# A change to a kernel

A Trainium2 kernel in raw Bass. Each change is traced through the code before it is run; then its result is given, and at the end why.

## The inputs

The reference program's inputs, by name, type and shape:

~~~text
x: float32 [128, 64, 256]
cond_2048: float32 [128, 512]
itok_S_0_1023: int32 [64]
mask_BxS_ik0: int32 [128, 64]
L0_cond_norm_scale: float32 [256]
L0_cond_norm_bias: float32 [256]
L0_cond_Wq: float32 [256, 256]
L0_cond_bq: float32 [256]
L0_cond_Wk: float32 [256, 256]
L0_cond_bk: float32 [256]
L0_cond_Wv: float32 [256, 256]
L0_cond_bv: float32 [256]
L0_cond_film_emb_W: float32 [512, 512]
L0_cond_film_emb_b: float32 [512]
L0_cond_film_norm_scale: float32 [256]
L0_cond_film_norm_bias: float32 [256]
L0_cond_film_out_W: float32 [256, 256]
L0_cond_film_out_b: float32 [256]
L1_cond_W_ada: float32 [512, 768]
L1_cond_b_ada: float32 [768]
L1_cond_gamma: float32 [256]
L1_cond_beta: float32 [256]
L1_cond_W_in: float32 [256, 1024]
L1_cond_conv_w: float32 [512, 1, 4]
L1_cond_conv_b: float32 [512]
L1_cond_W_xp: float32 [512, 96]
L1_cond_W_dt: float32 [64, 512]
L1_cond_b_dt: float32 [512]
L1_cond_A_log: float32 [512, 16]
L1_cond_D_param: float32 [512]
L1_cond_W_out: float32 [512, 256]
~~~

## The kernel

This version passes the check below. Parts that the changes do not touch are left out, as marked.

~~~python
from contextlib import ExitStack
import concourse.bass as bass
from concourse import mybir
ALU = mybir.AluOpType
ACT = mybir.ActivationFunctionType
AX = mybir.AxisListType
F32 = mybir.dt.float32
I32 = mybir.dt.int32
P = 128
BATCH, STEPS, D = 128, 64, 256
COND = 512
HEADS = 16
DH = D // HEADS
FB = D // P
TILES = BATCH * STEPS // P
SEQS = P // STEPS
DI, DS, DTR, TAPS = 512, 16, 64, 4
CB = DI // P
KC = COND // P
T = 4
CHUNKS = STEPS // T
TOK = T * P
ITEMS = DS * T
PAIR = 2 * T
DECAY_BANKS = 3
ON_VECTOR = (2, 5, 8, 11)
EPS = 1e-5
XRING = 4
def build(nc, x, cond, itok, mask, norm_scale, norm_bias, Wq, bq, Wk, bk, Wv, bv,
          film_W, film_b, film_norm_scale, film_norm_bias, film_out_W, film_out_b,
          W_ada, b_ada, gamma, beta, W_in, conv_w, conv_b, W_xp, W_dt, b_dt, A_log, D_param, W_out, out):
    x_tok = x.rearrange("b t f -> (b t) f")
    mask_flat = mask.rearrange("b t -> (b t)")
    resid = nc.dram_tensor("resid", (BATCH * STEPS, D), F32, kind="Internal").ap()
    normed = nc.dram_tensor("normed", (BATCH * STEPS, D), F32, kind="Internal").ap()
    ssm_out = nc.dram_tensor("ssm_out", (BATCH, STEPS, D), F32, kind="Internal").ap()
    resid_seq = resid.rearrange("(b t) f -> b t f", t=STEPS)
    normed_seq = normed.rearrange("(b t) f -> b t f", t=STEPS)
    with ExitStack() as ctx:
        def sem(name):
            return ctx.enter_context(nc.semaphore(name))
        def sb(name, shape, stack=ctx, dt=F32):
            return stack.enter_context(nc.sbuf_tensor(name, shape, dt))
        ident = sb("ident", [P, P])
        ones_row = sb("ones_row", [1, P])
        order = sb("order", [1, STEPS], dt=I32)
# ... lines 47 to 110 left out
        ssm_mem = ExitStack()
# ... lines 112 to 114 left out
        xs = sb("xs", [P, CB, TOK], ssm_mem)
        tmp = sb("tmp", [P, CB, TOK], ssm_mem)
        dtrT = sb("dtrT", [DTR, TOK], ssm_mem)
        bc = sb("bc", [P, 2, T, 2 * DS], ssm_mem)
        dtT = sb("dtT", [P, 2, CB, TOK], ssm_mem)
        dtx = sb("dtx", [P, 2, T, DI], ssm_mem)
        zs = sb("zs", [P, T, DI], ssm_mem)
        decay = sb("decay", [P, 4, CB, TOK], ssm_mem)
        c_diag = sb("c_diag", [P, 4, T, P], ssm_mem)
        state = sb("state", [P, DS, DI], ssm_mem)
        fresh = sb("fresh", [P, 2, 2, DI], ssm_mem)
        gT = sb("gT", [P, 2, CB, P], ssm_mem)
        part = sb("part", [P, T, DI], ssm_mem)
        yo = sb("yo", [P, 2, 2, D], ssm_mem)
        ssm_mem.close()
        end_mem = ExitStack()
        fin_r = sb("fin_r", [P, 2, 8, D], end_mem)
        fin_y = sb("fin_y", [P, 2, 8, D], end_mem)
        end_mem.close()
        bank = [ctx.enter_context(nc.psum_tensor(f"bank{i}", [P, 512], F32)) for i in range(8)]
        b_xT, b_qvp, b_kT, b_kq, b_at, b_y, b_ynT, b_fo_ps = bank
        y_bank = bank[0:4]
        dec_bank = bank[4:7]
        side = bank[7]
        s_x = [sem(f"x_loaded{i}") for i in range(XRING)]
        s_mk = [sem(f"mask_row_loaded{i}") for i in range(2)]
        s_cols = sem("columns_loaded")
# ... lines 142 to 156 left out
        S = {n: sem(n) for n in names}
# ... lines 158 to 160 left out
        def apart(eng):
            eng.sem_inc(s_apart, 1)
        def later(eng, s, tile, need=1):
            eng.wait_ge(s, tile + need)
        def reuse(eng, s, tile, slots):
            if not isinstance(tile, int) or tile >= slots:
                eng.wait_ge(s, tile + (1 - slots))
        def attention_iterations(eng, iteration):
            for j in range(4):
                iteration(j, j, [s for s in range(5) if j - s >= 0])
            with eng.Fori(4, TILES - 3, 4) as j0:
                for u in range(4):
                    iteration(j0 + u, u, [0, 1, 2, 3, 4])
            for j in range(TILES, TILES + 4):
                iteration(j, j % 4, [s for s in range(5) if j - s < TILES])
# ... lines 176 to 182 left out
        s_xtanh, s_xs = sem("x_tanh"), sem("xs_ready")
        s_ztanh, s_zs = sem("z_tanh"), sem("zs_ready")
        s_softexp, s_dt = sem("softplus_steps"), sem("dt_ready")
        s_dtxT = sem("dt_times_x")
        s_decay = sem("decay_ready")
        s_turned = sem("decay_turned")
        s_kept = sem("state_decayed")
        s_state = sem("state_updated")
        s_read = sem("state_read_out")
        s_part = sem("state_read_by_vector")
        s_cdiag = sem("c_diag_ready")
        s_skip = sem("skip_term_added")
        s_gated = sem("y_gated")
        s_summed = sem("y_shares_summed")
        s_yo = sem("y_rows_ready")
        s_y_out = [sem(f"y_rows_stored{i}") for i in range(2)]
        s_prep = sem("mamba_constants")
        s_prep_a = sem("mamba_constants_scalar")
        s_fin_r = [sem(f"final_resid_loaded{i}") for i in range(2)]
        s_fin_y = [sem(f"final_y_loaded{i}") for i in range(2)]
        s_sum = sem("final_sum")
        s_out = sem("out_stored")
        JOBS = ("turn0 turn1 out0 turn2 turn3 out1 z0 z1 z2 z3 "
                "h0 h1 u0 u1 u2 u3 dtr dt0 dt1 dt2 dt3 bc x0 x1 x2 x3").split()
        POSTS, ZS = 6, 4
        SLOTS = dict(zip(JOBS, ((1,), (2,), (3, 4, 5), (8,), (9,), (10, 11, 12), (15, 16), (17, 18), (19, 20), (21, 22),
                                (23,), (24,), (25, 26), (27, 28), (29, 30), (31, 32), (43, 44, 45, 46),
                                (48,), (49,), (50,), (51,), (52, 53, 54, 55), (60,), (61,), (62,), (63,))))
        TAP_SLOT = 28
        TAP_ORDER = [(m, w - m) for w in range(CB + TAPS - 2) for m in range(CB) if 0 <= w - m < TAPS - 1]
        def product(c, job):
            n = JOBS.index(job)
            if isinstance(c, int) and c == -1:
                return n - POSTS - ZS
            if isinstance(c, int) and c == CHUNKS:
                return len(JOBS) * (CHUNKS - 1) + (len(JOBS) - POSTS) + n
            return c * len(JOBS) + (len(JOBS) - POSTS - ZS - POSTS) + n
        def filled(eng, c, job):
            eng.wait_ge(s_side_filled, product(c, job) + 1)
        def moved(eng, c, job):
            eng.wait_ge(s_side_moved, product(c, job) + 1)
        def side_free(eng, c, job):
            n = product(c, job)
            if not isinstance(n, int) or n > 0:
                eng.wait_ge(s_side_moved, n)
        def reached(eng, s, value):
            if not isinstance(value, int) or value > 0:
                eng.wait_ge(s, value)
        def mamba_bodies(eng, body):
            body(-1, 1, False, False, True)
            body(0, 0, False, True, True)
            with eng.Fori(1, CHUNKS - 2, 2) as c0:
                for u in range(2):
                    body(c0 + u, (1 + u) % 2, True, True, True)
            body(CHUNKS - 1, 1, True, True, False)
            body(CHUNKS, 0, True, False, False)
        def item_of(i):
            pair, w = i // PAIR, i % PAIR
            return 2 * pair + w % 2, w // 2
        ON_TENSOR = [n for n in range(DS) if n not in ON_VECTOR]
        def reads_before(n, t, owners):
            i = n // 2 * PAIR + 2 * t + n % 2
            return sum(item_of(k)[0] in owners for k in range(i))
        def read_out(eng, c, n, t):
            owners, s = (ON_VECTOR, s_part) if n in ON_VECTOR else (ON_TENSOR, s_read)
            reached(eng, s, c * len(owners) * T + reads_before(n, t, owners) + 1)
        def attention_over(eng):
            for q in range(2):
                eng.wait_ge(s_x1_out[q], 16 * TILES // 2 + 16)
                eng.wait_ge(s_xh_out[q], 16 * TILES // 2 + 16)
        FIN = 8
        def mamba_sync(sp):
            attention_over(sp)
            sp.wait_ge(s_step, 5)
            def gather(c):
                for t in range(T):
                    row = sp.value_load(order[0:1, bass.ds(c * T + t, 1)], min_val=0, max_val=STEPS - 1)
                    sp.dma_start(xg[:, t:t + 1, :], normed_seq[:, bass.ds(row, 1), :]).then_inc(s_xg, 16)
            gather(0)
            def body(c, par, post, scan, pre):
                if post:
                    for q in range(2):
                        sp.wait_ge(s_yo, (c - 1) * 2 + q + 1)
                        apart(sp)
                        sp.dma_start(ssm_out[:, bass.ds((c - 1) * T + 2 * q, 2), :], yo[:, q, :, :])\
                            .then_inc(s_y_out[q], 16)
                if pre and not (isinstance(c, int) and c + 2 >= CHUNKS):
                    filled(sp, c, "h1")
                    apart(sp)
                    gather(c + 2)
            body(-1, 1, False, False, True)
            body(0, 0, False, True, True)
            with sp.Fori(1, CHUNKS - 4, 2) as c0:
                for u in range(2):
                    body(c0 + u, (1 + u) % 2, True, True, True)
            for c in range(CHUNKS - 3, CHUNKS + 1):
                body(c, c % 2, True, c < CHUNKS, c < CHUNKS - 1)
            for q in range(2):
                sp.wait_ge(s_y_out[q], 16 * CHUNKS + 16)
            def group(g, p):
                for t in range(FIN):
                    row = sp.value_load(order[0:1, bass.ds(g * FIN + t, 1)], min_val=0, max_val=STEPS - 1)
                    sp.dma_start(fin_y[:, p, t:t + 1, :], ssm_out[:, bass.ds(row, 1), :]).then_inc(s_fin_y[p], 16)
                sp.dma_start(fin_r[:, p, :, :], resid_seq[:, bass.ds(g * FIN, FIN), :]).then_inc(s_fin_r[p], 16)
            def store(g, p):
                sp.wait_ge(s_sum, g + 1)
                sp.dma_start(out[:, bass.ds(g * FIN, FIN), :], fin_r[:, p, :, :]).then_inc(s_out, 16)
            group(0, 0)
            for g in range(STEPS // FIN):
                if g + 1 < STEPS // FIN:
                    if g >= 1:
                        sp.wait_ge(s_out, 16 * g)
                    group(g + 1, (g + 1) % 2)
                store(g, g % 2)
            sp.wait_ge(s_out, 16 * (STEPS // FIN))
        def mamba_gpsimd(gp):
            attention_over(gp)
            gp.memset(raw[:, :, 0:(TAPS - 1) * P], 0.0).then_inc(s_carried, 1)
            def make_diag(c, par, n):
                if n >= 4:
                    if n - 4 in ON_TENSOR:
                        read_out(gp, c, n - 4, T - 1)
                elif not (isinstance(c, int) and c == 0):
                    read_out(gp, c - 1, n + DS - 4, T - 1)
                if n == 0:
                    moved(gp, c - 1, "bc")
                gp.tensor_tensor(c_diag[:, n % 4, :, :], ident[:, None, :].to_broadcast([P, T, P]),
                                 bc[:, par, :, DS + n:DS + n + 1].to_broadcast([P, T, P]), ALU.mult)\
                    .then_inc(s_cdiag, 1)
            def body(c, par, post, scan, pre):
                for pair in range(DS // 2):
                    for k in range(2):
                        if pair < DS // 2 - 1 and scan and 2 * pair + 2 + k in ON_TENSOR:
                            make_diag(c, par, 2 * pair + 2 + k)
                    if pre and pair == 1:
                        gp.wait_ge(s_xg, (c + 2) * 16 * T)
                        gp.tensor_tensor(xg[:, :, :], xg[:, :, :], mod_scale[:, None, :].to_broadcast([P, T, D]),
                                         ALU.mult).then_inc(s_modulated, 1)
                        gp.wait_ge(s_modulated, (c + 1) * 2 + 1)
                        gp.tensor_tensor(xg[:, :, :], xg[:, :, :], mod_shift[:, None, :].to_broadcast([P, T, D]),
                                         ALU.add).then_inc(s_modulated, 1)
                        if not (isinstance(c, int) and c == -1):
                            gp.wait_ge(s_tap, (c + 1) * 3 * CB)
                            apart(gp)
                            gp.tensor_copy(raw[:, :, 0:(TAPS - 1) * P], raw[:, :, TOK:TOK + (TAPS - 1) * P])\
                                .then_inc(s_carried, 1)
                    if pre and pair == 7:
                        gp.wait_ge(s_dt, (c + 2) * CB)
                        gp.wait_ge(s_xs, (c + 2) * CB)
                        gp.tensor_tensor(tmp[:, :, :], dtT[:, 1 - par, :, :], xs[:, :, :], ALU.mult)\
                            .then_inc(s_dtxT, 1)
                    if pre and pair == DS // 2 - 1:
                        for k in range(2):
                            make_diag(c + 1, 1 - par, k)
            mamba_bodies(gp, body)
        def mamba_tensor(pe):
            attention_over(pe)
            pe.wait_ge(s_prep, 1)
            def turn_decay(c, i):
                n, t = item_of(i)
                pe.wait_ge(s_decay, c * ITEMS + n * CB + CB)
                before = {0: -1, 1: -3, 2: -2}.get(i, i - DECAY_BANKS)
                reached(pe, s_state, c * ITEMS + before + 1)
                for m in range(CB):
                    mm = pe.transpose(dec_bank[i % DECAY_BANKS][:, m * P:(m + 1) * P],
                                      decay[:, n % 4, m, t * P:(t + 1) * P], ident[:, :])
                mm.then_inc(s_turned, 1)
            def read_state(c, i):
                n, t = item_of(i)
                pe.wait_ge(s_state, c * ITEMS + i + 1)
                pe.wait_ge(s_cdiag, c * len(ON_TENSOR) + ON_TENSOR.index(n) + 1)
                h = state[:, n, :] if t == T - 1 else fresh[:, n % 2, t % 2, :]
                pe.matmul(y_bank[t][:, :], c_diag[:, n % 4, t, :], h, start=False, stop=(n == DS - 1),
                          skip_group_check=True).then_inc(s_read, 1)
            def skip_term(c, t):
                if t == 0:
                    pe.wait_ge(s_xs, (c + 1) * CB)
                reached(pe, s_summed, (c - 1) * T + t + 1)
                for m in range(CB):
                    mm = pe.matmul(y_bank[t][:, m * P:(m + 1) * P], xs[:, m, t * P:(t + 1) * P], d_diag[:, m, :],
                                   start=(m == 0), stop=False, skip_group_check=True)
                mm.then_inc(s_skip, 1)
            def fill(c, par, job, piece):
                pieces = len(SLOTS[job])
                if piece == 0:
                    side_free(pe, c, job)
                kind, k = (job[:-1], int(job[-1])) if job[-1].isdigit() else (job, 0)
                if kind == "turn":
                    pe.wait_ge(s_gated, (c - 1) * T + k + 1)
                    for m in range(CB):
                        mm = pe.transpose(side[:, m * P:(m + 1) * P], zs[:, k, m * P:(m + 1) * P], ident[:, :])
# ... lines 374 to 408 left out
                if piece == pieces - 1:
                    mm.then_inc(s_side_filled, 1)
            def body(c, par, post, scan, pre):
                for i in range(ITEMS):
                    if i + 2 < ITEMS:
                        if scan:
                            turn_decay(c, i + 2)
                    elif pre:
                        turn_decay(c + 1, i + 2 - ITEMS)
                    if scan and i in (1, 3, 5, 7):
                        skip_term(c, i // 2)
                    for n, job in enumerate(JOBS):
                        if i in SLOTS[job] and (post if n < POSTS else scan if n < POSTS + ZS else pre):
                            fill(c, par, job, SLOTS[job].index(i))
                    if scan and i >= 2 and item_of(i - 2)[0] in ON_TENSOR:
                        read_state(c, i - 2)
                if scan:
                    read_state(c, ITEMS - 2)
                    read_state(c, ITEMS - 1)
            mamba_bodies(pe, body)
        def mamba_scalar(act):
# ... lines 430 to 432 left out
            act.wait_ge(s_prep, 1)
            def make_decay(c, par, n, m):
                reached(act, s_turned, c * ITEMS + (n // 2 - 2) * PAIR + PAIR - 1 + n % 2)
                if n == 0:
                    act.wait_ge(s_dt, c * CB + m + 1)
                act.activation(decay[:, n % 4, m, :], dtT[:, par, m, :], ACT.Exp, scale=decay_rate[:, m, n:n + 1])\
                    .then_inc(s_decay, 1)
            def move(c, par, job):
                filled(act, c, job)
                kind, k = (job[:-1], int(job[-1])) if job[-1].isdigit() else (job, 0)
# ... lines 443 to 462 left out
                elif kind == "dt":
                    ins = act.activation(dtT[:, 1 - par, k, :], side[:, :], ACT.Identity, bias=dt_bias[:, k:k + 1])
                elif kind == "x":
                    ins = act.activation(dtx[:, 1 - par, k, :], side[:, :], ACT.Copy)
                ins.then_inc(s_side_moved, 1)
                if kind == "u":
                    moved(act, c, job)
                    if k == 0:
                        reached(act, s_skip, (c + 1) * T)
                    act.activation(xs[:, k, :], raw[:, k, (TAPS - 1) * P:], ACT.Identity,
                                   scale=taps[:, k, TAPS - 1:TAPS], bias=conv_bias[:, k:k + 1]).then_inc(s_tap0, 1)
            flat = tmp[:, :, :].rearrange("p a b -> p (a b)")
            def body(c, par, post, scan, pre):
                for i in range(ITEMS):
                    n, m = 2 * (i // PAIR + 1) + (i % PAIR) // CB, i % CB
                    if n < DS:
                        if scan:
                            make_decay(c, par, n, m)
                    elif pre:
                        make_decay(c + 1, 1 - par, n - DS, m)
                    for k, job in enumerate(JOBS):
                        if min(SLOTS[job][-1] + 1, ITEMS - 1) == i and job[:3] != "out" and \
                                (post if k < POSTS else scan if k < POSTS + ZS else pre):
                            move(c, par, job)
                    if scan and i == 24:
                        moved(act, c, "z3")
                        act.activation(flat, zs[:, :, :].rearrange("p a b -> p (a b)"), ACT.Tanh, scale=0.5)\
                            .then_inc(s_ztanh, 1)
                    if pre and i in [TAP_SLOT + 6 + 2 * m for m in range(CB)]:
                        m = (i - TAP_SLOT - 6) // 2
                        act.wait_ge(s_tap, (c + 1) * len(TAP_ORDER) + TAP_ORDER.index((m, TAPS - 2)) + 1)
                        if m == 0:
                            reached(act, s_zs, (c + 1) * T)
                        act.activation(tmp[:, m, :], xs[:, m, :], ACT.Tanh, scale=0.5).then_inc(s_xtanh, 1)
                    if pre and i == 53:
                        v = dtT[:, 1 - par, :, :].rearrange("p a b -> p (a b)")
                        moved(act, c, "dt3")
                        act.wait_ge(s_xs, (c + 2) * CB)
                        act.activation(flat, v, ACT.Abs).then_inc(s_softexp, 1)
                        act.wait_ge(s_softexp, (c + 1) * 3 + 1)
                        act.activation(flat, flat, ACT.Exp, scale=-1.0).then_inc(s_softexp, 1)
                        act.wait_ge(s_softexp, (c + 1) * 3 + 2)
                        act.activation(flat, flat, ACT.Ln, bias=1.0).then_inc(s_softexp, 1)
            mamba_bodies(act, body)
        def mamba_vector(ve):
            attention_over(ve)
            ve.wait_ge(s_ssm_w, 16 * 6)
            ve.tensor_scalar(w_xp[:, :, 0:DTR], w_xp[:, :, 0:DTR], 0.5, None, ALU.mult).then_inc(s_step, 1)
            ve.tensor_scalar(w_xp[:, :, DTR:DTR + DS], w_xp[:, :, DTR:DTR + DS], 0.25, None, ALU.mult)\
                .then_inc(s_step, 1)
            ve.tensor_scalar(w_xp[:, :, DTR + DS:], w_xp[:, :, DTR + DS:], 0.5, None, ALU.mult).then_inc(s_step, 1)
            for m in range(CB):
                ve.tensor_scalar(d_diag[:, m, :], ident[:, :], d_col[:, m:m + 1], 0.5, ALU.mult, ALU.mult)\
                    .then_inc(s_step, 1)
            ve.wait_ge(s_prep_a, 1)
            ve.tensor_scalar(decay_rate[:, :, :], decay_rate[:, :, :], -1.0, None, ALU.mult).then_inc(s_step, 1)
            ve.memset(state[:, :, :], 0.0).then_inc(s_step, 1)
            ve.wait_ge(s_step, 19 + 9)
            ve.sem_inc(s_prep, 1)
            def keep_state(c, i):
                n, t = item_of(i)
                h = state[:, n, :] if t == 0 else fresh[:, n % 2, (t - 1) % 2, :]
                ve.wait_ge(s_turned, c * ITEMS + i + 1)
                reached(ve, s_state, c * ITEMS + i - 1)
                ve.tensor_tensor(dec_bank[i % DECAY_BANKS][:, :], dec_bank[i % DECAY_BANKS][:, :], h, ALU.mult)\
                    .then_inc(s_kept, 1)
            def feed_state(c, par, i):
                n, t = item_of(i)
                h = state[:, n, :] if t == T - 1 else fresh[:, n % 2, t % 2, :]
                if i < PAIR and i % 2 == 0:
                    moved(ve, c - 1, f"x{t}")
                ve.wait_ge(s_kept, c * ITEMS + i + 1)
                if t == 2:
                    read_out(ve, c, n, 0)
                elif t < 2 and n >= 2:
                    read_out(ve, c, n - 2, 2 - t)
                elif t < 2 and not (isinstance(c, int) and c == 0):
                    read_out(ve, c - 1, n + DS - 2, 2 - t)
                ve.scalar_tensor_tensor(h, dtx[:, par, t, :], bc[:, par, t, n:n + 1], dec_bank[i % DECAY_BANKS][:, :],
                                        ALU.mult, ALU.add).then_inc(s_state, 1)
            def read_part(c, par, i):
                n, t = item_of(i)
                h = state[:, n, :] if t == T - 1 else fresh[:, n % 2, t % 2, :]
                coef = bc[:, par, t, DS + n:DS + n + 1]
                ve.wait_ge(s_state, c * ITEMS + i + 1)
                if n == ON_VECTOR[0]:
                    ins = ve.tensor_scalar(part[:, t, :], h, coef, None, ALU.mult)
                else:
                    ve.wait_ge(s_part, c * len(ON_VECTOR) * T + reads_before(n, t, ON_VECTOR) - T + 1)
                    ins = ve.scalar_tensor_tensor(part[:, t, :], h, coef, part[:, t, :], ALU.mult, ALU.add)
                ins.then_inc(s_part, 1)
            def rows(c, q):
                filled(ve, c, f"out{q}")
                ve.wait_ge(s_y_out[q], c * 16)
                ve.tensor_tensor(yo[:, q, :, :], side[:, :].rearrange("p (a b) -> p a b", b=D),
                                 mod_gate[:, None, :].to_broadcast([P, 2, D]), ALU.mult).then_inc(s_side_moved, 1)
                moved(ve, c, f"out{q}")
                ve.sem_inc(s_yo, 1)
            def body(c, par, post, scan, pre):
                if post:
                    ve.wait_ge(s_read, c * len(ON_TENSOR) * T)
                    ve.wait_ge(s_part, c * len(ON_VECTOR) * T)
                    ve.wait_ge(s_zs, c * T)
                for i in range(0, ITEMS, 2):
                    if post and i < 2 * T:
                        t = i // 2
                        ve.tensor_tensor(part[:, t, :], y_bank[t][:, :], part[:, t, :], ALU.add).then_inc(s_summed, 1)
                    if scan:
                        keep_state(c, i)
                        keep_state(c, i + 1)
                    if post and i < 2 * T:
                        ve.wait_ge(s_summed, (c - 1) * T + t + 1)
                        ve.tensor_tensor(zs[:, t, :], part[:, t, :], zs[:, t, :], ALU.mult).then_inc(s_gated, 1)
                    if scan:
                        feed_state(c, par, i)
                        feed_state(c, par, i + 1)
                        for k in (i - 2, i - 1):
                            if k >= 0 and item_of(k)[0] in ON_VECTOR:
                                read_part(c, par, k)
                    if post and i == 6:
                        rows(c, 0)
                    if post and i == 14:
                        rows(c, 1)
                    if scan and 26 <= i < 26 + 2 * T:
                        t = (i - 26) // 2
                        ve.wait_ge(s_ztanh, c + 1)
                        ve.scalar_tensor_tensor(zs[:, t, :], tmp[:, t, :], 1.0, zs[:, t, :], ALU.add, ALU.mult)\
                            .then_inc(s_zs, 1)
                    for at, (m, k) in enumerate(TAP_ORDER):
                        if pre and i == TAP_SLOT + 2 * (m + k):
                            ve.wait_ge(s_tap0, (c + 1) * CB + m + 1)
                            if k:
                                ve.wait_ge(s_tap, (c + 1) * len(TAP_ORDER) + TAP_ORDER.index((m, k - 1)) + 1)
                            ve.scalar_tensor_tensor(xs[:, m, :], raw[:, m, k * P:k * P + TOK], taps[:, m, k:k + 1],
                                                    xs[:, m, :], ALU.mult, ALU.add).then_inc(s_tap, 1)
                    if pre and TAP_SLOT + 8 <= i < TAP_SLOT + 8 + 2 * CB:
                        m = (i - TAP_SLOT - 8) // 2
                        ve.wait_ge(s_xtanh, (c + 1) * CB + m + 1)
                        ve.scalar_tensor_tensor(xs[:, m, :], tmp[:, m, :], 1.0, xs[:, m, :], ALU.add, ALU.mult)\
                            .then_inc(s_xs, 1)
                    if pre and i == 54:
                        ve.wait_ge(s_softexp, (c + 2) * 3)
                        for m in range(CB):
                            v = dtT[:, 1 - par, m, :]
                            ve.scalar_tensor_tensor(v, v, 0.0, tmp[:, m, :], ALU.max, ALU.add).then_inc(s_dt, 1)
            mamba_bodies(ve, body)
            for g in range(STEPS // FIN):
                p = g % 2
                ve.wait_ge(s_fin_r[p], 16 * (g // 2 + 1))
                ve.wait_ge(s_fin_y[p], 16 * FIN * (g // 2 + 1))
                ve.tensor_tensor(fin_r[:, p, :, :], fin_r[:, p, :, :], fin_y[:, p, :, :], ALU.add).then_inc(s_sum, 1)
        @block.sync
        def _(sp):
            with nc.allow_non_contiguous_dma(reason="short per-feature vectors"):
                for dst, src in ((ns_col, norm_scale), (nb_col, norm_bias), (bk_col, bk),
                                 (fns_col, film_norm_scale), (fnb_col, film_norm_bias), (fb_col, film_b),
                                 (conv_bias, conv_b), (dt_bias, b_dt), (d_col, D_param)):
                    sp.dma_start(dst, src.rearrange("(c p) -> p c", p=P)).then_inc(s_cols, 16)
            sp.dma_start(cond_s[:, :], cond).then_inc(s_cond, 16)
            sp.dma_start(film_w[:, :, :], film_W.rearrange("(c p) n -> p c n", p=P)).then_inc(s_cond, 16)
            sp.dma_start(ada_w[:, :, :], W_ada.rearrange("(c p) n -> p c n", p=P)).then_inc(s_cond, 16)
            sp.dma_start(b_mod[:, :], b_ada.rearrange("(a n) -> a n", a=1)).then_inc(s_cond, 16)
            sp.dma_start(gamma_bc[:, :], gamma.rearrange("(a n) -> a n", a=1).to_broadcast([P, D])).then_inc(s_cond, 16)
            sp.dma_start(beta_bc[:, :], beta.rearrange("(a n) -> a n", a=1).to_broadcast([P, D])).then_inc(s_cond, 16)
            sp.dma_start(mask_i[:, :], mask_flat.rearrange("(k p) -> k p", p=P)).then_inc(s_cond, 16)
            sp.dma_start(order_i[:, :], itok.rearrange("(a n) -> a n", a=1)).then_inc(s_cond, 16)
            for dst, src in ((w_qv[:, :, 0:D], Wq), (w_qv[:, :, D:2 * D], Wv), (w_k[:, :, :], Wk),
                             (w_fo[:, :, :], film_out_W)):
                sp.dma_start(dst, src.rearrange("(c p) n -> p c n", p=P)).then_inc(s_attn_w, 16)
            for dst, src in ((b_qv[:, 0:D], bq), (b_qv[:, D:2 * D], bv), (b_fo[:, :], film_out_b)):
                sp.dma_start(dst, src.rearrange("(a n) -> a n", a=1)).then_inc(s_attn_w, 16)
            def iteration(j, u, stages):
                if 0 in stages:
                    reuse(sp, S["x1_ready"], j, XRING)
                    apart(sp)
                    sp.dma_start(xt[:, u, :], x_tok[bass.ts(j, P), :]).then_inc(s_x[u], 16)
                    reuse(sp, S["mneg_ready"], j, 2)
                    apart(sp)
                    sp.dma_start(mask_bc[:, u % 2, :],
                                 mask_flat[bass.ts(j, P)].rearrange("(a n) -> a n", a=1).to_broadcast([P, P]))\
                        .then_inc(s_mk[u % 2], 16)
                if 4 in stages:
                    k, p = j - 4, u % 2
                    later(sp, S["x1_ready"], k)
                    apart(sp)
                    sp.dma_start(resid[bass.ts(k, P), :], x1[:, p, :]).then_inc(s_x1_out[p], 16)
                    later(sp, S["xh_ready"], k)
                    apart(sp)
                    sp.dma_start(normed[bass.ts(k, P), :], xh[:, p, :]).then_inc(s_xh_out[p], 16)
                if isinstance(j, int) and j == 3:
                    for dst, src in ((w_in[:, :, :], W_in), (w_xp[:, :, :], W_xp), (w_out[:, :, :], W_out)):
                        sp.dma_start(dst, src.rearrange("(c p) n -> p c n", p=P)).then_inc(s_ssm_w, 16)
                    sp.dma_start(w_dt[:, :], W_dt).then_inc(s_ssm_w, 16)
                    sp.dma_start(decay_rate[:, :, :], A_log.rearrange("(c p) n -> p c n", p=P)).then_inc(s_ssm_w, 16)
                    sp.dma_start(taps[:, :, :], conv_w.rearrange("(c p) o k -> p c (o k)", p=P)).then_inc(s_ssm_w, 16)
            attention_iterations(sp, iteration)
            mamba_sync(sp)
        @block.gpsimd
        def _(gp):
            gp.memset(ident[:, :], 0.0).then_inc(s_pool, 1)
            gp.memset(head_mask[:, :, :], 1.0).then_inc(s_pool, 1)
            gp.memset(half_pow[:, :], -0.5).then_inc(s_pool, 1)
            gp.memset(ones_row[:, :], 1.0).then_inc(s_pool, 1)
            gp.wait_ge(s_pool, 4)
            gp.affine_select(out=ident[:, :], in_=ident[:, :], compare_op=ALU.not_equal, fill=1.0, base=0,
                             pattern=[[-1, P]], channel_multiplier=1).then_inc(s_pool, 1)
            hm = head_mask[:, :, :].rearrange("p a (g c) -> p a g c", c=DH)
            gp.affine_select(out=hm, in_=hm, compare_op=ALU.is_ge, fill=0.0, base=0,
                             pattern=[[0, 4], [-DH, P // DH], [0, DH]], channel_multiplier=1).then_inc(s_pool, 1)
            gp.wait_ge(s_pool, 6)
            gp.affine_select(out=hm, in_=hm, compare_op=ALU.is_ge, fill=0.0, base=DH - 1,
                             pattern=[[0, 4], [DH, P // DH], [0, DH]], channel_multiplier=-1).then_inc(s_pool, 1)
            gp.wait_ge(s_pool, 7)
            def rsqrt(norm, slot, tile, meanvar, plus, done):
                later(gp, S[meanvar], tile)
                apart(gp)
                gp.tensor_scalar(rstd[:, norm, slot, 1:2], mv[:, norm, slot, 1:2], EPS, None, ALU.add)\
                    .then_inc(S[plus], 1)
                later(gp, S[plus], tile)
                gp.tensor_tensor(rstd[:, norm, slot, 0:1], rstd[:, norm, slot, 1:2], half_pow[:, :], ALU.pow)\
                    .then_inc(S[done], 1)
            def iteration(j, u, stages):
                if 0 in stages:
                    rsqrt(0, u % 2, j, "x_meanvar", "x_plus", "x_rstd")
                if 2 in stages:
                    rsqrt(1, u % 2, j - 2, "y_meanvar", "y_plus", "y_rstd")
                if 3 in stages:
                    rsqrt(2, (u + 1) % 2, j - 3, "x1_meanvar", "x1_plus", "x1_rstd")
            attention_iterations(gp, iteration)
            mamba_gpsimd(gp)
# ... lines 693 to 715 left out
            def heads_product(p, q):
                rows = slice(q * STEPS, (q + 1) * STEPS)
                for h in range(FB):
                    mm = pe.matmul(b_at[:, (q * FB + h) * P:(q * FB + h + 1) * P], vt[rows, p, h * P:(h + 1) * P],
                                   kq[rows, p, h * P:(h + 1) * P], start=True, stop=True)
                return mm
# ... lines 722 to 793 left out
        def _(act):
            act.wait_ge(s_cond, 16 * 8)
            act.activation(cond_t[:, :], cond_s[:, :], ACT.Tanh, scale=0.5).then_inc(s_ae, 1)
            act.wait_ge(s_pe, 1)
            act.activation(cond_T[:, :, :].rearrange("p a b -> p (a b)"), bank[0][:, :], ACT.Copy).then_inc(s_ae, 1)
            def iteration(j, u, stages):
                p0, p1 = u % 2, (u - 1) % 2
                if 3 in stages:
                    later(act, S["film_in"], j - 3)
                    reuse(act, S["film_act"], j - 3, 1)
                    act.activation(fth[:, :], fu[:, :], ACT.Tanh, scale=0.5).then_inc(S["film_tanh"], 1)
                if 1 in stages:
                    k = j - 1
                    later(act, S["k_shifted"], k)
                    kk = kT[:, p1, :, :].rearrange("p a b -> p (a b)")
                    act.activation(kk, kk, ACT.Exp).then_inc(S["k_exp"], 1)
                    later(act, S["q_shifted"], k)
                    act.activation(qe[:, p1, :], qe[:, p1, :], ACT.Exp).then_inc(S["q_exp"], 1)
                    reuse(act, S["at_ready"], k, 2)
                    act.activation(vt[:, p1, :], b_qvp[:, D:2 * D], ACT.Copy, scale=keep[:, bass.ds(k, 1)])\
                        .then_inc(S["v_ready"], 1)
                if 0 in stages:
                    later(act, S["xT_ready"], j)
                    reuse(act, S["qv_ready"], j, 2)
                    for c in range(FB):
                        ins = act.activation(xnT[:, p0, c, :], b_xT[:, c * P:(c + 1) * P], ACT.Identity,
                                             scale=ns_col[:, c:c + 1], bias=nb_col[:, c:c + 1])
                    ins.then_inc(S["xnT_ready"], 1)
                if 1 in stages:
                    k = j - 1
                    later(act, S["kq_turned"], k)
                    reuse(act, S["y_ready"], k, 2)
                    act.activation(kq[:, p1, :], b_kq[:, :], ACT.Copy).then_inc(S["kq_ready"], 1)
            act.wait_ge(s_const, 1)
            attention_iterations(act, iteration)
            mamba_scalar(act)
        @block.vector
        def _(ve):
# ... lines 832 to 837 left out
            ve.wait_ge(s_step, 1)
            ve.tensor_scalar(cond_s[:, :], cond_t[:, :], 0.5, None, ALU.mult).then_inc(s_ve, 1)
            ve.tensor_scalar(mask_f[:, :], mask_i[:, :], 1.0, None, ALU.not_equal).then_inc(s_ve, 1)
            ve.tensor_copy(order_f[:, 0, :], order_i[:, :]).then_inc(s_step, 1)
            ve.wait_ge(s_step, 2)
            ve.tensor_scalar(order_f[:, 1, :], order_f[:, 0, :], 0.0, float(STEPS), ALU.is_lt, ALU.mult)\
                .then_inc(s_step, 1)
            ve.wait_ge(s_step, 3)
            ve.tensor_tensor(order_f[:, 0, :], order_f[:, 0, :], order_f[:, 1, :], ALU.add).then_inc(s_step, 1)
            ve.wait_ge(s_step, 4)
            ve.tensor_scalar(order[:, :], order_f[:, 0, :], 0.0, float(STEPS - 1), ALU.max, ALU.min)\
# ... lines 849 to 853 left out
            for c in range(FB):
                ve.tensor_scalar(film_s[:, c, :], bank[2][:, c * P:(c + 1) * P], fb_col[:, c:c + 1], 1.0,
                                 ALU.add, ALU.add).then_inc(s_step, 1)
                ve.tensor_scalar(film_t[:, c, :], bank[2][:, (2 + c) * P:(3 + c) * P], fb_col[:, 2 + c:3 + c], None,
                                 ALU.add).then_inc(s_step, 1)
            ve.wait_ge(s_step, 10)
            for c in range(FB):
                ve.scalar_tensor_tensor(film_t[:, c, :], film_s[:, c, :], fnb_col[:, c:c + 1], film_t[:, c, :],
                                        ALU.mult, ALU.add).then_inc(s_step, 1)
            ve.wait_ge(s_step, 12)
            for c in range(FB):
# ... lines 865 to 869 left out
            ve.scalar_tensor_tensor(mod_shift[:, :], bank[3][:, D:2 * D], 1.0, beta_bc[:, :], ALU.add, ALU.mult)\
                .then_inc(s_step, 1)
            ve.tensor_scalar(mod_gate[:, :], bank[4][:, 0:D], 0.5, None, ALU.mult).then_inc(s_step, 1)
            ve.wait_ge(s_step, 17)
            ve.tensor_tensor(mod_shift[:, :], bank[3][:, 0:D], mod_shift[:, :], ALU.add).then_inc(s_step, 1)
            ve.wait_ge(s_attn_w, 16 * 7)
            ve.tensor_scalar(w_fo[:, :, :], w_fo[:, :, :], 0.5, None, ALU.mult).then_inc(s_step, 1)
            ve.wait_ge(s_step, 19)
            ve.wait_ge(s_pool, 7)
            ve.sem_inc(s_const, 1)
            def norm(src, slot, p, tile, stats_done, meanvar_done):
                ve.bn_stats(stats[:, slot, :], src).then_inc(S[stats_done], 1)
                later(ve, S[stats_done], tile)
                apart(ve)
                ve.bn_aggr(mv[:, slot, p, :], stats[:, slot, :]).then_inc(S[meanvar_done], 1)
            def iteration(j, u, stages):
# ... lines 886 to 895 left out
                if 3 in stages:
                    later(ve, S["ynT_ready"], j3)
                    reuse(ve, S["film_act"], j3, 1)
                    for c in range(FB):
                        for q in range(SEQS):
                            a = c * P + q * STEPS
                            ins = ve.tensor_scalar(fu[:, a:a + STEPS], b_ynT[:, a:a + STEPS],
                                                   film_s[:, c, bass.ds(j3 * SEQS + q, 1)],
                                                   film_t[:, c, bass.ds(j3 * SEQS + q, 1)], ALU.mult, ALU.add)
                    ins.then_inc(S["film_in"], 1)
                if 1 in stages:
                    kk = kT[:, p1, :, :]
                    later(ve, S["kT_ready"], j1)
                    reuse(ve, S["kq_turned"], j1, 2)
                    for c in range(FB):
                        ins = ve.scalar_tensor_tensor(kk[:, c * SEQS:(c + 1) * SEQS, :].rearrange("p a b -> p (a b)"),
                                                      b_kT[:, c * P:(c + 1) * P], bk_col[:, c:c + 1], mneg[:, p1, :],
                                                      ALU.add, ALU.add)
                    ins.then_inc(S["k_biased"], 1)
                    later(ve, S["k_biased"], j1)
                    ve.tensor_reduce(kmax[:, :], kk, AX.X, ALU.max).then_inc(S["k_max"], 1)
                    later(ve, S["k_max"], j1)
                    ve.tensor_tensor(kk, kk, kmax[:, :, None].to_broadcast([P, FB * SEQS, STEPS]), ALU.subtract)\
# ... lines 919 to 933 left out
                if 3 in stages:
                    later(ve, S["film_tanh"], j3)
                    reuse(ve, S["proj_ready"], j3, 1)
                    ve.scalar_tensor_tensor(fs[:, :, :].rearrange("p a b -> p (a b)"), fth[:, :], 1.0, fu[:, :],
                                            ALU.add, ALU.mult).then_inc(S["film_act"], 1)
                if 1 in stages:
                    later(ve, S["qv_ready"], j1)
                    qps = b_qvp[:, 0:D].rearrange("p (h e) -> p h e", e=DH)
                    ve.tensor_reduce(qmax[:, :], qps, AX.X, ALU.max).then_inc(S["q_max"], 1)
                    later(ve, S["q_max"], j1)
                    ve.tensor_tensor(qe[:, p1, :].rearrange("p (h e) -> p h e", e=DH), qps,
# ... lines 945 to 954 left out
                if 1 in stages:
                    later(ve, S["k_exp"], j1)
                    ve.tensor_reduce(ksum[:, :], kk, AX.X, ALU.add).then_inc(S["k_sum"], 1)
                    later(ve, S["q_exp"], j1)
                    ve.tensor_reduce(qsum[:, :], qe[:, p1, :].rearrange("p (h e) -> p h e", e=DH), AX.X, ALU.add)\
# ... lines 960 to 981 left out
_INS = ['x', 'cond_2048', 'itok_S_0_1023', 'mask_BxS_ik0', 'L0_cond_norm_scale', 'L0_cond_norm_bias',
# ... lines 983 to 987 left out
_OUTS = [((BATCH, STEPS, D), 'float32')]
def kernel(**inputs):
# ... lines 990 to 995 left out
    for name in _INS:
        a = _np.ascontiguousarray(inputs[name])
        arrays[f"in_{name}_dram"] = a
        args.append(nc.dram_tensor(f"in_{name}_dram", a.shape, _mybir.dt.from_np(a.dtype), kind="ExternalInput").ap())
    for i, (shape, dtype) in enumerate(_OUTS):
        dt = _mybir.dt.from_np(_np.dtype(dtype))
        args.append(nc.dram_tensor(f"out_{i}_dram", shape, dt, kind="ExternalOutput").ap())
# ... lines 1003 to 1007 left out
~~~

## The check

Each version is built for the chip and then run in the instruction-level simulator with its race detector on. The run must end, and the outputs must be finite and agree with the reference within bounds. A version can fail by a data race, a semaphore race, a deadlock, NaN or inf, wrong values, a read of memory that it has not written, or a refusal by the build. The simulator fills memory that was never written with NaN and refuses most reads of bytes that still belong to an earlier tile.

## Change 1, to the kernel above

~~~diff
--- before.py
+++ after.py
@@ -23,9 +23,10 @@
 ITEMS = DS * T
 PAIR = 2 * T
 DECAY_BANKS = 3
-ON_VECTOR = (2, 5, 8, 11)
+ON_POOL = (1, 3, 5, 7, 9, 11, 13)
 EPS = 1e-5
 XRING = 4
+FIN = 8
 def build(nc, x, cond, itok, mask, norm_scale, norm_bias, Wq, bq, Wk, bk, Wv, bv,
           film_W, film_b, film_norm_scale, film_norm_bias, film_out_W, film_out_b,
           W_ada, b_ada, gamma, beta, W_in, conv_w, conv_b, W_xp, W_dt, b_dt, A_log, D_param, W_out, out):
@@ -125,11 +126,12 @@
         fresh = sb("fresh", [P, 2, 2, DI], ssm_mem)
         gT = sb("gT", [P, 2, CB, P], ssm_mem)
         part = sb("part", [P, T, DI], ssm_mem)
+        scaled = sb("scaled", [P, 2, DI], ssm_mem)
         yo = sb("yo", [P, 2, 2, D], ssm_mem)
         ssm_mem.close()
         end_mem = ExitStack()
-        fin_r = sb("fin_r", [P, 2, 8, D], end_mem)
-        fin_y = sb("fin_y", [P, 2, 8, D], end_mem)
+        fin_r = sb("fin_r", [P, STEPS // FIN, FIN, D], end_mem)
+        fin_y = sb("fin_y", [P, STEPS // FIN, FIN, D], end_mem)
         end_mem.close()
         bank = [ctx.enter_context(nc.psum_tensor(f"bank{i}", [P, 512], F32)) for i in range(8)]
         b_xT, b_qvp, b_kT, b_kq, b_at, b_y, b_ynT, b_fo_ps = bank
@@ -189,7 +191,8 @@
         s_kept = sem("state_decayed")
         s_state = sem("state_updated")
         s_read = sem("state_read_out")
-        s_part = sem("state_read_by_vector")
+        s_part = sem("state_scaled_by_c")
+        s_added = sem("scaled_state_added")
         s_cdiag = sem("c_diag_ready")
         s_skip = sem("skip_term_added")
         s_gated = sem("y_gated")
@@ -198,8 +201,8 @@
         s_y_out = [sem(f"y_rows_stored{i}") for i in range(2)]
         s_prep = sem("mamba_constants")
         s_prep_a = sem("mamba_constants_scalar")
-        s_fin_r = [sem(f"final_resid_loaded{i}") for i in range(2)]
-        s_fin_y = [sem(f"final_y_loaded{i}") for i in range(2)]
+        s_fin_r = [sem(f"final_resid_loaded{i}") for i in range(STEPS // FIN)]
+        s_fin_y = [sem(f"final_y_loaded{i}") for i in range(STEPS // FIN)]
         s_sum = sem("final_sum")
         s_out = sem("out_stored")
         JOBS = ("turn0 turn1 out0 turn2 turn3 out1 z0 z1 z2 z3 "
@@ -239,18 +242,17 @@
         def item_of(i):
             pair, w = i // PAIR, i % PAIR
             return 2 * pair + w % 2, w // 2
-        ON_TENSOR = [n for n in range(DS) if n not in ON_VECTOR]
+        ON_TENSOR = [n for n in range(DS) if n not in ON_POOL]
         def reads_before(n, t, owners):
             i = n // 2 * PAIR + 2 * t + n % 2
             return sum(item_of(k)[0] in owners for k in range(i))
         def read_out(eng, c, n, t):
-            owners, s = (ON_VECTOR, s_part) if n in ON_VECTOR else (ON_TENSOR, s_read)
+            owners, s = (ON_POOL, s_part) if n in ON_POOL else (ON_TENSOR, s_read)
             reached(eng, s, c * len(owners) * T + reads_before(n, t, owners) + 1)
         def attention_over(eng):
             for q in range(2):
                 eng.wait_ge(s_x1_out[q], 16 * TILES // 2 + 16)
                 eng.wait_ge(s_xh_out[q], 16 * TILES // 2 + 16)
-        FIN = 8
         def mamba_sync(sp):
             attention_over(sp)
             sp.wait_ge(s_step, 5)
@@ -277,23 +279,20 @@
                     body(c0 + u, (1 + u) % 2, True, True, True)
             for c in range(CHUNKS - 3, CHUNKS + 1):
                 body(c, c % 2, True, c < CHUNKS, c < CHUNKS - 1)
+            def store(g):
+                sp.wait_ge(s_sum, g + 1)
+                sp.dma_start(out[:, g * FIN:(g + 1) * FIN, :], fin_r[:, g, :, :]).then_inc(s_out, 16)
             for q in range(2):
                 sp.wait_ge(s_y_out[q], 16 * CHUNKS + 16)
-            def group(g, p):
+            for g in range(STEPS // FIN):
+                sp.dma_start(fin_r[:, g, :, :], resid_seq[:, g * FIN:(g + 1) * FIN, :]).then_inc(s_fin_r[g], 16)
                 for t in range(FIN):
-                    row = sp.value_load(order[0:1, bass.ds(g * FIN + t, 1)], min_val=0, max_val=STEPS - 1)
-                    sp.dma_start(fin_y[:, p, t:t + 1, :], ssm_out[:, bass.ds(row, 1), :]).then_inc(s_fin_y[p], 16)
-                sp.dma_start(fin_r[:, p, :, :], resid_seq[:, bass.ds(g * FIN, FIN), :]).then_inc(s_fin_r[p], 16)
-            def store(g, p):
-                sp.wait_ge(s_sum, g + 1)
-                sp.dma_start(out[:, bass.ds(g * FIN, FIN), :], fin_r[:, p, :, :]).then_inc(s_out, 16)
-            group(0, 0)
-            for g in range(STEPS // FIN):
-                if g + 1 < STEPS // FIN:
-                    if g >= 1:
-                        sp.wait_ge(s_out, 16 * g)
-                    group(g + 1, (g + 1) % 2)
-                store(g, g % 2)
+                    row = sp.value_load(order[0:1, g * FIN + t:g * FIN + t + 1], min_val=0, max_val=STEPS - 1)
+                    sp.dma_start(fin_y[:, g, t:t + 1, :], ssm_out[:, bass.ds(row, 1), :]).then_inc(s_fin_y[g], 16)
+                if g >= 2:
+                    store(g - 2)
+            store(STEPS // FIN - 2)
+            store(STEPS // FIN - 1)
             sp.wait_ge(s_out, 16 * (STEPS // FIN))
         def mamba_gpsimd(gp):
             attention_over(gp)
@@ -309,8 +308,19 @@
                 gp.tensor_tensor(c_diag[:, n % 4, :, :], ident[:, None, :].to_broadcast([P, T, P]),
                                  bc[:, par, :, DS + n:DS + n + 1].to_broadcast([P, T, P]), ALU.mult)\
                     .then_inc(s_cdiag, 1)
+            def add_part(c, n, t):
+                at = (ON_POOL.index(n) - 1) * T + t
+                gp.wait_ge(s_part, c * len(ON_POOL) * T + at + T + 1)
+                if at >= T:
+                    gp.wait_ge(s_added, c * (len(ON_POOL) - 1) * T + at - T + 1)
+                gp.tensor_tensor(part[:, t, :], part[:, t, :], scaled[:, at % 2, :], ALU.add).then_inc(s_added, 1)
             def body(c, par, post, scan, pre):
                 for pair in range(DS // 2):
+                    if scan and pair:
+                        for n in (2 * pair - 2, 2 * pair - 1):
+                            if n in ON_POOL[1:]:
+                                for t in range(T):
+                                    add_part(c, n, t)
                     for k in range(2):
                         if pair < DS // 2 - 1 and scan and 2 * pair + 2 + k in ON_TENSOR:
                             make_diag(c, par, 2 * pair + 2 + k)
@@ -471,6 +481,18 @@
                         reached(act, s_skip, (c + 1) * T)
                     act.activation(xs[:, k, :], raw[:, k, (TAPS - 1) * P:], ACT.Identity,
                                    scale=taps[:, k, TAPS - 1:TAPS], bias=conv_bias[:, k:k + 1]).then_inc(s_tap0, 1)
+            def scale_state(c, par, i):
+                n, t = item_of(i)
+                h = state[:, n, :] if t == T - 1 else fresh[:, n % 2, t % 2, :]
+                act.wait_ge(s_state, c * ITEMS + i + 1)
+                first = n == ON_POOL[0]
+                at = (ON_POOL.index(n) - 1) * T + t
+                if first:
+                    reached(act, s_gated, (c - 1) * T + t + 1)
+                else:
+                    reached(act, s_added, c * (len(ON_POOL) - 1) * T + at - 1)
+                act.activation(part[:, t, :] if first else scaled[:, at % 2, :], h, ACT.Copy,
+                               scale=bc[:, par, t, DS + n:DS + n + 1]).then_inc(s_part, 1)
             flat = tmp[:, :, :].rearrange("p a b -> p (a b)")
             def body(c, par, post, scan, pre):
                 for i in range(ITEMS):
@@ -480,6 +502,8 @@
                             make_decay(c, par, n, m)
                     elif pre:
                         make_decay(c + 1, 1 - par, n - DS, m)
+                    if scan and i >= 2 and item_of(i - 2)[0] in ON_POOL:
+                        scale_state(c, par, i - 2)
                     for k, job in enumerate(JOBS):
                         if min(SLOTS[job][-1] + 1, ITEMS - 1) == i and job[:3] != "out" and \
                                 (post if k < POSTS else scan if k < POSTS + ZS else pre):
@@ -540,17 +564,6 @@
                     read_out(ve, c - 1, n + DS - 2, 2 - t)
                 ve.scalar_tensor_tensor(h, dtx[:, par, t, :], bc[:, par, t, n:n + 1], dec_bank[i % DECAY_BANKS][:, :],
                                         ALU.mult, ALU.add).then_inc(s_state, 1)
-            def read_part(c, par, i):
-                n, t = item_of(i)
-                h = state[:, n, :] if t == T - 1 else fresh[:, n % 2, t % 2, :]
-                coef = bc[:, par, t, DS + n:DS + n + 1]
-                ve.wait_ge(s_state, c * ITEMS + i + 1)
-                if n == ON_VECTOR[0]:
-                    ins = ve.tensor_scalar(part[:, t, :], h, coef, None, ALU.mult)
-                else:
-                    ve.wait_ge(s_part, c * len(ON_VECTOR) * T + reads_before(n, t, ON_VECTOR) - T + 1)
-                    ins = ve.scalar_tensor_tensor(part[:, t, :], h, coef, part[:, t, :], ALU.mult, ALU.add)
-                ins.then_inc(s_part, 1)
             def rows(c, q):
                 filled(ve, c, f"out{q}")
                 ve.wait_ge(s_y_out[q], c * 16)
@@ -561,7 +574,7 @@
             def body(c, par, post, scan, pre):
                 if post:
                     ve.wait_ge(s_read, c * len(ON_TENSOR) * T)
-                    ve.wait_ge(s_part, c * len(ON_VECTOR) * T)
+                    ve.wait_ge(s_added, c * (len(ON_POOL) - 1) * T)
                     ve.wait_ge(s_zs, c * T)
                 for i in range(0, ITEMS, 2):
                     if post and i < 2 * T:
@@ -576,9 +589,6 @@
                     if scan:
                         feed_state(c, par, i)
                         feed_state(c, par, i + 1)
-                        for k in (i - 2, i - 1):
-                            if k >= 0 and item_of(k)[0] in ON_VECTOR:
-                                read_part(c, par, k)
                     if post and i == 6:
                         rows(c, 0)
                     if post and i == 14:
@@ -607,10 +617,9 @@
                             ve.scalar_tensor_tensor(v, v, 0.0, tmp[:, m, :], ALU.max, ALU.add).then_inc(s_dt, 1)
             mamba_bodies(ve, body)
             for g in range(STEPS // FIN):
-                p = g % 2
-                ve.wait_ge(s_fin_r[p], 16 * (g // 2 + 1))
-                ve.wait_ge(s_fin_y[p], 16 * FIN * (g // 2 + 1))
-                ve.tensor_tensor(fin_r[:, p, :, :], fin_r[:, p, :, :], fin_y[:, p, :, :], ALU.add).then_inc(s_sum, 1)
+                ve.wait_ge(s_fin_r[g], 16)
+                ve.wait_ge(s_fin_y[g], 16 * FIN)
+                ve.tensor_tensor(fin_r[:, g, :, :], fin_r[:, g, :, :], fin_y[:, g, :, :], ALU.add).then_inc(s_sum, 1)
         @block.sync
         def _(sp):
             with nc.allow_non_contiguous_dma(reason="short per-feature vectors"):
~~~

### Trace

1. The hunks in order.
 - Constants: `ON_VECTOR` becomes `ON_POOL = (1, 3, 5, 7, 9, 11, 13)`, and `FIN` moves to the top.
 - SBUF: `scaled` [P,2,512] is new; `fin_r` and `fin_y` grow to eight groups.
 - Semaphores: `s_part` is renamed, `s_added` is new, and `s_fin_r`/`s_fin_y` have eight entries each.
 - `ON_TENSOR` and `read_out` use the new set.
 - Sync tail: all loads are issued ahead, without slot reuse, and stores trail by two groups.
 - GpSimd: `add_part` is added at the start of each pair after the first.
 - ScalarE: `scale_state` is added at step i for item i-2.
 - VectorE: `read_part` is removed with its `s_state` and `s_part` waits; the post wait moves to `s_added`; the final sum indexes by g.

2. The owner sets with numbers. `ON_TENSOR` is now 0, 2, 4, 6, 8, 10, 12, 14, 15: nine states, 36 reads a chunk. `ON_POOL` has seven, so `s_part` rises by 28 a chunk. `s_added` rises by 6*4 = 24. VectorE's `ve.wait_ge(s_added, c * (len(ON_POOL) - 1) * T)` asks for 24c after c chunks, which matches.

3. `scaled` slots. For n=3, t=0, `at`=0; for n=13, t=3, `at`=23. ScalarE waits for `at - 1` adds before writing slot `at % 2`, so the add of `at-2` is complete. GpSimd waits `at + T + 1` on `s_part`: four first-state writes plus at+1 scaled writes. At chunk 0, at=0 the ScalarE threshold is -1 and is skipped; slot 0 then has no earlier reader. The buffer handshake is exact.

4. `part`. State 1 writes `part[:, t, :]` by ScalarE after `reached(act, s_gated, (c - 1) * T + t + 1)`; that gated multiply was the last reader of the slot. The first add on slot t (at = t < 4) waits `s_part` past all four first writes; later adds wait `s_added` at `at - T + 1`, which is the previous add on the same t. VectorE reads after all 24. Ordered.

5. Can ScalarE and GpSimd block each other? ScalarE at step 15 (item 13, n=3, t=2, at=2) needs one add. GpSimd reaches that add at pair 2, after `make_diag` of 4 in pair 1, which needs the read of (0,3), issued by TensorE at step 8. That needs decays of n=2 at most (`turn_decay` of item 10), which ScalarE has made by step 3. At pair 7 GpSimd adds state 13 first, then waits `s_dt`; ScalarE's softplus at step 53 comes before its item 53 stalls at step 55, on at=20, whose add is not behind `s_dt`. No cycle shows.

6. `fresh` and `state` reuse. `feed_state` uses `read_out`, which now sends 1, 3, ... 13 to `s_part`, incremented by the ScalarE read of `h`. For n=1 in chunk c the earlier user of the slot is 15, a TensorE state, so `s_read` is used; for n=15 it is 13 through `s_part`. `state[:, 1, :]` is rewritten at t=3 after the t=2 wait on this chunk's (1,0) read, which is behind the old (1,3) read on in-order ScalarE. Closed.

7. Engine legality. GpSimd touches `part` and `scaled`, both SBUF. ScalarE takes a [P,1] `scale` from `bc`, and the Trainium skill's ScalarE page allows a per-partition pointer scale.

8. `c_diag` and `s_cdiag`. TensorE waits `pe.wait_ge(s_cdiag, c * len(ON_TENSOR) + ON_TENSOR.index(n) + 1)`, which assumes nine increments a chunk in the order of `ON_TENSOR`. Does GpSimd make exactly those? In the pair loop the filter `2 * pair + 2 + k in ON_TENSOR` yields 2, 4, 6, 8, 10, 12, 14, 15: eight. The start of the next chunk is
`for k in range(2): make_diag(c + 1, 1 - par, k)`
with no filter. It makes n=0 and n=1. Under the old set both belonged to TensorE; now 1 is in `ON_POOL`. So GpSimd increments ten times a chunk while TensorE counts nine.

9. First trip. In `body(-1)`, pair 7, GpSimd makes diagonals 0 and 1: `s_cdiag` = 2. In `body(0)`, pair 0, it makes diagonal 2: `s_cdiag` = 3. TensorE's read of (n=2, t=0) is item 8; its threshold is 0*9 + 1 + 1 = 2, which the diagonal of state 1 already meets. TensorE then reads `c_diag[:, 2, 0, :]` with no wait on the instruction that writes slot 2.

10. Does another chain order that pair? The read also waits `s_state` >= 9, from VectorE's feed of item 8. That feed waits `s_kept` and `read_out(0, 0, 2)` on `s_read`; earlier feeds wait on `s_part` for (1,0), which ScalarE posts with no `s_added` wait. ScalarE's first effective `s_added` wait is at step 15. GpSimd's modulation comes in pair 1 and serves later products (h0 has slot 23). TensorE's step 10 comes before these. The printed lines show no edge from diagonal 2 to the read.

11. Middle trips. The surplus grows by one a chunk: at chunk c, before diagonal 2, the count is 10c + 2 against a need of 9c + 2. At c=8 the count is 82 when GpSimd has only started the chunk, and the read of n=14 asks for 72+8 = 80. The `s_cdiag` waits soon hold nothing back. The old read before a rewrite is still guarded by `read_out`; writer-to-reader order is lost. Early waits cause no hang.

12. Slot 3 for n=15: its previous user is 15 of the chunk before; `n - 4` = 11 is not in `ON_TENSOR`, so no wait of its own. The earlier `read_out(gp, c, 10, T - 1)` for n=14 counts past the whole earlier chunk on `s_read`. Closed.

13. Tail. The new `fin` buffers take 2*64 KiB, below the printed `ssm_mem` buffers' roughly 159 KiB that they overlay. Loads begin after both `s_y_out` waits at 16*CHUNKS+16, when the scan is over. Each group has its own semaphore: 16 for `fin_r` and 16*8 for `fin_y`. `store` waits `s_sum` g+1. Consistent.

14. Weighing. The added scaling and summing path closes. The one fault is the unfiltered `make_diag(c + 1, 1 - par, k)` against a count of nine. It removes the order between GpSimd's write of `c_diag` and TensorE's read from chunk 0 on, on every schedule. GpSimd may in practice be ahead, so stale or unwritten values are only possible, while the missing order is certain. The forecast is a data race on `c_diag`.

Verdict before the run: it fails with a data race (chance of passing: 5 in 100).

### Result

The version failed with a data race.

~~~text
RaceCondition: Single-core race (core 0)
READ(c_diag) without proper synchronization with prior op WRITE(c_diag) which is Pool instruction #403, but this READ is only synchronized with Pool instructions through #402.
Prior Instruction I-1834 :  PL TensorTensor out=[dt.float32@c_diag_set+1024:[[2048, 128], [1, 512]]] in=[dt.float32@ident_set:[[128, 128], [0, 4], [1, 128]], dt.float32@bc_set+18:[[256, 128], [32, 4], [0, 128]]] op=AluOpType.mult  update:S[c_diag_ready]++1
Current Instruction I-3101 :  PE Matmult wait:S[c_diag_ready]>=2 out=[dt.float32@bank0_set:[[512, 128], [1, 512]]] in=[dt.float32@fresh_set:[[2048, 128], [1, 512]], dt.float32@c_diag_set+1024:[[2048, 128], [1, 128]]] start_tensor_calc=False stop_tensor_calc=False tile_size=(128, 128) tile_position=(0, 0)  update:S[state_read_out]++1
~~~

## Trying a fix

Steps 8 and 9 found this fault. The Matmult waits `c_diag_ready` >= 2, reached at Pool #402 (diagonal 1), but reads `c_diag` + 1024, slot 2. Pool #403 fills that slot from `bc` + 18, state 2. The unfiltered `make_diag(c + 1, 1 - par, k)` needs the `ON_TENSOR` filter.

~~~diff
--- before.py
+++ after.py
@@ -344,5 +344,6 @@
                     if pre and pair == DS // 2 - 1:
                         for k in range(2):
-                            make_diag(c + 1, 1 - par, k)
+                            if k in ON_TENSOR:
+                                make_diag(c + 1, 1 - par, k)
             mamba_bodies(gp, body)
         def mamba_tensor(pe):
~~~

GpSimd now makes diagonal 0 ahead and eight more in the chunk, in the order of `ON_TENSOR`, so nine increments meet TensorE's count. The read of state 2 waits for the instruction that fills slot 2. Diagonal 1 had no reader, so its `s_part` wait can go. The restored waits could expose a deadlock, or the race may have hidden a fault in the new sums or the tail; the recounted handshakes close, which makes a pass likely. Chance of passing: 88 in 100.

The patched version passed the check.

The run confirms that filtering the look-ahead call ends the race and that no second fault shows in the check; the patched version was not run on a chip. The patch cures the fault: it drops only the diagonal of state 1, which nothing reads, with its `s_part` wait. The division of work and the tail stay as the change made them. The printed lines show no other call in need of the filter.

## Why change 1 failed

The deciding rule is in TensorE's wait: a threshold built from `ON_TENSOR` names the right producer only if GpSimd increments `s_cdiag` once for each state of that list, in its order. The passing kernel had the same unfiltered loop, but its `ON_TENSOR` held 0 and 1, so twelve increments a chunk met a count of twelve.

A chip could be harmed too. The Trainium skill's architecture overview says that engines run in parallel and synchronize only through semaphores, so TensorE could multiply by an old or unwritten diagonal (not run).

The trace in hindsight. The forecast was right, by the true cause. Steps 8 and 9 decided it, and the failing run settles step 10's doubt that another chain might order the pair. The patched version's pass agrees.

Step 5 has one false detail. "That needs decays of n=2 at most" is wrong: item 9, turned before TensorE's read at step 8, is n=3, so `s_decay` must reach 16, which ScalarE completes at step 7. Its no-cycle finding survives the correction.

To carry over. When states move from one engine to another, recount every increment of a semaphore whose threshold uses the owner list, including producer calls outside the filtered loop, such as those that prepare the next chunk.
